# A change to a kernel

A Trainium2 kernel in raw Bass. Each change is traced through the code before it is run; then its result is given, and at the end why.

## The inputs

From the reference program:

~~~python
kernel_name = 'mk_decoder_preln_d1_seqx_r4_48fa4e'
~~~

The reference program's inputs, by name, type and shape:

~~~text
x: float32 [32, 256, 256]
ctx_1024: float32 [32, 256, 256]
mask_BxS_ik0: int32 [32, 256]
L0_attn_Wq: float32 [256, 1024]
L0_attn_Wk: float32 [256, 1024]
L0_attn_Wv: float32 [256, 1024]
L0_attn_Wo: float32 [1024, 256]
L0_xattn_Wq: float32 [256, 1024]
L0_xattn_Wkv: float32 [256, 2048]
L0_xattn_Wout: float32 [1024, 256]
L0_xattn_bout: float32 [256]
L0_ffn_Wg: float32 [256, 8]
L0_ffn_We: float32 [8, 256, 256]
L0_ffn_be: float32 [8, 256]
~~~

## The kernel

This version passes the check below. Parts that the changes do not touch are left out, as marked.

~~~python
from contextlib import ExitStack
import numpy as np
import concourse.bass as bass
from concourse import mybir
F32 = mybir.dt.float32
F32R = mybir.dt.float32r
I32 = mybir.dt.int32
U32 = mybir.dt.uint32
ALU = mybir.AluOpType
ACT = mybir.ActivationFunctionType
AX = mybir.AxisListType
B, T, D = 32, 256, 256
H, HD = 16, 64
E = 8
P = 128
NT = T // P
NC = D // P
HG = 4
GW = HG * HD
NG = H // HG
# ... lines 21 to 25 left out
SLOTS = 36
DRAIN = (16, 20)
P_BUFS = 3
GATE_STEPS = 8
STATS = 4
def head_in(s):
    off, s = divmod(s, SLOTS)
    if DRAIN[0] <= s < DRAIN[1]:
        return None
    return off, (s if s < DRAIN[0] else s - (DRAIN[1] - DRAIN[0])), s
def meets_values(s):
    if s % SLOTS == DRAIN[0] + 1:
        return head_in(s - 3)
    if s % 2 or s % SLOTS == DRAIN[0] + 2:
        return None
    return head_in(s - 4)
def projects(s):
    if s % SLOTS == DRAIN[0] + 2:
# ... lines 44 to 65 stand in the diff
    ctx = ExitStack()
    with ctx:
        def sb(name, shape, dt=F32):
            return ctx.enter_context(nc.sbuf_tensor(name, shape, dt))
        class Signal:
            def __init__(self, name, per, step=1):
                self.sem = ctx.enter_context(nc.semaphore(name))
                self.per, self.step = per, step
            def at(self, b, off, k):
                value = b * (self.per * self.step) + (off * self.per + k) * self.step
                return max(value, 0) if isinstance(b, int) else value
        w_hi = sb("w_hi", [P, 8, NC * H * HD], F32R)
        w_lo = sb("w_lo", [P, 8, NC * H * HD], F32R)
        we_hi = sb("we_hi", [P, NC, E * D], F32R)
        we_lo = sb("we_lo", [P, NC, E * D], F32R)
        wg_f = sb("wg_f", [P, NC, E])
        wg_hi = sb("wg_hi", [P, NC, E], F32R)
# ... lines 83 to 90 left out
        x_in = sb("x_in", [P, NT, D])
        x1 = sb("x1", [P, NT, D])
        xn = sb("xn", [P, NT, D])
        ctx_in = xn[:]
# ... lines 95 to 99 left out
        gatesT, bout_sb = rope_b[0:E, 0, 0:T], rope_b[:, 1, 0:D]
        q_both = sb("q_both", [P, 2, HG, T], F32R)
        k_both = sb("k_both", [P, 2, HG, T], F32R)
# ... lines 103 to 111 left out
        mask_i = sb("mask_i", [P, NT], I32)
# ... lines 113 to 127 left out
        g_val = sb("g_val", [P, NT, 2])
        g_first = sb("g_first", [P, NT, E])
        g_second = sb("g_second", [P, NT, E])
        gates = sb("gates", [P, NT, E])
        waiter = sb("waiter", [P, 1])
        def bank(name):
            return ctx.enter_context(nc.psum_tensor(name, [P, 512], F32))
        score_ps = [bank(f"score_ps{i}") for i in range(2)]
        pT_ps = [bank(f"pT_ps{i}") for i in range(2)]
        unit_ps = [bank(f"unit_ps{i}") for i in range(2)]
        oT_ps = bank("oT_ps")
        wo_ps = bank("wo_ps")
        stage_in = [ctx.enter_context(nc.semaphore(f"stage_in{i}")) for i in range(P_BUFS + 2)]
        small_in = ctx.enter_context(nc.semaphore("small_in"))
        stage_hi = ctx.enter_context(nc.semaphore("stage_hi"))
        stage_done = ctx.enter_context(nc.semaphore("stage_done"))
        wg_split = ctx.enter_context(nc.semaphore("wg_split"))
# ... lines 145 to 150 stand in the diff
        scored = Signal("scored", NH)
        probs_turned = Signal("probs_turned", NH)
        pv_done = Signal("pv_done", NH // 2)
        wo_done = Signal("wo_done", 2 * NG)
        qk_projected = Signal("qk_projected", 2 * NG)
        v_projected = Signal("v_projected", 2 * NG)
        q_turned = Signal("q_turned", 2 * NG)
        k_turned = Signal("k_turned", 2 * NG)
        ctx_turned = Signal("ctx_turned", 1)
        xs_turned = Signal("xs_turned", 2)
        xf_turned = Signal("xf_turned", 1)
        logits_done = Signal("logits_done", 1)
        gates_turned = Signal("gates_turned", 1)
        bias_done = Signal("bias_done", 1)
        expert_done = Signal("expert_done", E)
        exp_done = Signal("exp_done", NH)
        pT_ready = Signal("pT_ready", NH)
        q_hi_ready = Signal("q_hi_ready", 2 * NG)
        k_hi_ready = Signal("k_hi_ready", 2 * NG)
        ctx_hi_ready = Signal("ctx_hi_ready", 1)
        xs_hi_ready = Signal("xs_hi_ready", 2)
        xf_hi_ready = Signal("xf_hi_ready", 1)
        oT_hi_ready = Signal("oT_hi_ready", 2 * NG)
        v_ready = Signal("v_ready", 2 * NG)
        gate_exp = Signal("gate_exp", 1)
        max_found = Signal("max_found", H)
        max_ready = Signal("max_ready", NH)
# ... lines 178 to 184 stand in the diff
        oT_ready = Signal("oT_ready", 2 * NG)
        resid_done = [Signal(f"resid_done{i}", 1) for i in range(2)]
        x_moved = Signal("x_moved", 1)
        mask_ready = Signal("mask_ready", 1)
        ln_step = [Signal(f"ln_step{i}", 3) for i in range(3)]
        ln_out = [Signal(f"ln_out{i}", 1) for i in range(3)]
        gate_max = Signal("gate_max", 1)
        gate_step = Signal("gate_step", GATE_STEPS)
        gatesT_ready = Signal("gatesT_ready", 1)
        bias_added = Signal("bias_added", 1)
        expert_added = Signal("expert_added", 2 * E)
        inv_ready = Signal("inv_ready", NH)
        probs_ready = Signal("probs_ready", NH)
        roped = Signal("roped", 2 * NG)
        rope_step = Signal("rope_step", 2 * NG)
        rstd_ready = [Signal(f"rstd_ready{i}", 1) for i in range(3)]
        def exists(b, off):
            return not isinstance(b, int) or 0 <= b + off < B
        def read_signal(kind, g):
            return {"QP": (rope_split, 2 * g + 1), "KP": (rope_split, 2 * g + 2), "V": (v_ready, g + 1),
                    "QT": (q_ready, g + 1), "KT": (k_ready, g + 1), "CT": (ctx_ready, 1),
                    "L1": (xs_ready, 1), "L2": (xs_ready, 2), "L3": (xf_ready, 1), "LG": (gate_exp, 1),
                    "GT": (gatesT_ready, 1), "BI": (bias_added, 1), "EX": (expert_added, 2 * g + 2)}[kind]
        def bank_before(b, at):
            prev, back = at - 1, 0
# ... lines 210 to 223 stand in the diff
            return ps[i * HD:(i + 1) * HD, :].rearrange("p (c n) -> p c n", c=2)
        def head_half(both, g, i, at):
            return both[at * HD:(at + 1) * HD, g % 2, :, :].rearrange("p (c i) n -> p i c n", i=2)[:, i]
        def flat(ap):
            return ap.rearrange("p a n -> p (a n)")
        def pieces(hi, lo):
            return ((lo[0], hi[1]), (hi[0], lo[1]), (hi[0], hi[1]))
        stages = [probs[:, i, :, :].rearrange("p a n -> p (a n)") for i in range(P_BUFS)] + \
                 [pT[:, i, :, :].rearrange("p a n -> p (a n)") for i in range(2)]
        def stage_list():
            out = []
            for m, (w, c0) in enumerate(((sq_d, 0), (sk_d, 0), (sv_d, 0), (so_d, None), (cq_d, 0),
                                         (ckv_d, 0), (ckv_d, H * HD), (co_d, None))):
                for j in range(4):
                    if c0 is None:
                        src = w[2 * j * P:(2 * j + 2) * P, :].rearrange("(c p) n -> p c n", p=P)
                    else:
# ... lines 241 to 247 left out
            return out
        STAGES = stage_list()
        def bodies(engine, body):
            body(-1)
            body(0)
            with engine.Fori(1, B - 1) as b:
                body(b)
            body(B - 1)
            body(B)
        block = ctx.enter_context(nc.Block())
        @block.sync
        def _(sp):
            for j, (src, _, _) in enumerate(STAGES):
                slot = j % len(stages)
                if j >= len(stages):
                    sp.wait_ge(stage_done, j - len(stages) + 1)
                dst = stages[slot]
# ... lines 265 to 288 stand in the diff
        def _(pe):
            pe.wait_ge(stage_done, len(STAGES))
            pe.wait_ge(wg_split, 2)
            pe.wait_ge(consts, 4)
            def token_major(ps, src_hi, src_lo, m, g):
                for t in range(NT):
                    n = 0
                    for c in range(NC):
                        for a, w in pieces((src_hi, w_hi), (src_lo, w_lo)):
                            cols = c * H * HD + g * GW
                            last = nc.tensor.matmul(ps[:, t * GW:(t + 1) * GW], a[:, c, t * P:(t + 1) * P],
                                                    w[:, m, cols:cols + GW], start=n == 0, stop=n == 3 * NC - 1)
                            n += 1
                return last
            def dim_major(ps, src_hi, src_lo, m, g):
                for j in range(2):
                    n = 0
# ... lines 306 to 326 left out
            def unit(b, s, n, kind, g, off):
                at = unit_bank(s, n)
                ps = unit_ps[at % 2]
                before, boff, k = bank_before(b, at)
                pe.wait_ge(before.sem, before.at(b, boff, k))
                if kind in ("QP", "KP"):
                    pe.wait_ge(xs_ready.sem, xs_ready.at(b, off, 1))
                    token_major(ps, xs_hi, xs_lo, 0 if kind == "QP" else 1, g).then_inc(qk_projected.sem, 1)
                elif kind == "V" and g < NG:
                    pe.wait_ge(xs_ready.sem, xs_ready.at(b, off, 1))
                    token_major(ps, xs_hi, xs_lo, 2, g).then_inc(v_projected.sem, 1)
                elif kind == "V":
                    pe.wait_ge(ctx_ready.sem, ctx_ready.at(b, off, 1))
                    token_major(ps, ct_hi, ct_lo, 6, g - NG).then_inc(v_projected.sem, 1)
                elif kind == "QT" and g < NG:
                    pe.wait_ge(roped.sem, roped.at(b, off, 2 * g + 1))
                    turn(ps, rope_a).then_inc(q_turned.sem, 1)
                elif kind == "KT" and g < NG:
                    pe.wait_ge(roped.sem, roped.at(b, off, 2 * g + 2))
                    turn(ps, rope_a).then_inc(k_turned.sem, 1)
                elif kind == "QT":
                    pe.wait_ge(xs_ready.sem, xs_ready.at(b, off, 2))
                    dim_major(ps, xs_hi, xs_lo, 4, g - NG).then_inc(q_turned.sem, 1)
                elif kind == "KT":
                    pe.wait_ge(ctx_ready.sem, ctx_ready.at(b, off, 1))
                    dim_major(ps, ct_hi, ct_lo, 5, g - NG).then_inc(k_turned.sem, 1)
                elif kind == "CT":
                    pe.wait_ge(ctx_loaded.sem, ctx_loaded.at(b, off, 1))
                    turn(ps, ctx_in).then_inc(ctx_turned.sem, 1)
                elif kind in ("L1", "L2"):
                    i = 0 if kind == "L1" else 1
                    pe.wait_ge(ln_out[i].sem, ln_out[i].at(b, off, 1))
                    turn(ps, xn).then_inc(xs_turned.sem, 1)
                elif kind == "L3":
                    pe.wait_ge(ln_out[2].sem, ln_out[2].at(b, off, 1))
                    turn(ps, xn).then_inc(xf_turned.sem, 1)
                elif kind == "LG":
# ... lines 364 to 367 left out
                elif kind == "GT":
# ... lines 369 to 371 left out
                    last.then_inc(gates_turned.sem, 1)
                elif kind == "BI":
                    pe.wait_ge(gatesT_ready.sem, gatesT_ready.at(b, off, 1))
                    for t in range(NT):
                        last = nc.tensor.matmul(ps[:, t * D:(t + 1) * D], gatesT[:, t * P:(t + 1) * P],
                                                be_sb, start=True, stop=True)
                    last.then_inc(bias_done.sem, 1)
                else:
                    j, t = divmod(g, NT)
                    tile_product(ps[:], t, we_hi, we_lo, 2 * j * D, 2 * D).then_inc(expert_done.sem, 1)
            def scores(b, s, h):
                g, hl = divmod(h, HG)
                back = next(head_in(s - i) for i in (2, 4, 6, 8) if head_in(s - i))
                read = exp_done if back[1] < H else max_ready
                pe.wait_ge(read.sem, read.at(b, back[0], back[1] + 1))
                if hl == 0:
                    pe.wait_ge(q_ready.sem, q_ready.at(b, 0, g + 1))
                    pe.wait_ge(k_ready.sem, k_ready.at(b, 0, g + 1))
                    if g >= NG:
                        pe.wait_ge(k_copied.sem, k_copied.at(b, 0, g - NG + 1))
                r, c = HD * (hl % 2), hl // 2
                for t in range(NT):
                    ps = score_ps[s % 2][:, t * T:(t + 1) * T]
                    cols = slice(t * P, (t + 1) * P)
                    if g < NG:
                        own = slice(r, r + HD)
                        q_hi, q_lo = q_both[own, g % 2, c, cols], q_both[own, g % 2, 2 + c, cols]
                        k_hi = k_both[own, g % 2, c, :]
                        products = ((q_hi, k_lo[own, g % 2, c, :]), (q_lo, k_hi), (q_hi, k_hi))
                    else:
                        products = ((q_both[r:r + HD, g % 2, hl, cols], k_lo[r:r + HD, g % 2, c, :]),
                                    (q_both[:, g % 2, hl, cols], k_both[:, g % 2, hl, :]))
                    for i, (q, k) in enumerate(products):
                        last = nc.tensor.matmul(ps, q, k, start=i == 0, stop=i == len(products) - 1)
                last.then_inc(scored.sem, 1)
            def turn_probs(b, s):
                off, h, hs = head_in(s - 2)
                if not exists(b, off):
                    return
# ... lines 411 to 418 left out
            def values(b, s):
                off, h, hs = meets_values(s)
                if not exists(b, off):
# ... lines 422 to 435 left out
            def project(b, s):
                off, h, _ = projects(s)
                if not exists(b, off):
# ... lines 439 to 442 left out
                if g == NG:
                    pe.wait_ge(resid_done[0].sem, resid_done[0].at(b, off, 1))
                pe.wait_ge(oT_ready.sem, oT_ready.at(b, off, g + 1))
                m = 3 if g < NG else 7
                gg = g % NG
                for t in range(NT):
                    for c in range(2):
                        for i, (o, w) in enumerate(pieces((oT_hi, w_hi), (oT_lo, w_lo))):
                            cols = (2 * gg + c) * D
                            last = nc.tensor.matmul(wo_ps[:, t * D:(t + 1) * D], o[:, c, t * P:(t + 1) * P],
                                                    w[:, m, cols:cols + D],
                                                    start=gg == 0 and t == 0 and c == 0 and i == 0,
                                                    stop=gg == NG - 1 and c == 1 and i == 2,
                                                    skip_group_check=True)
                last.then_inc(wo_done.sem, 1)
            def body(b):
                for s in range(SLOTS):
                    if head_in(s) and exists(b, 0):
                        scores(b, s, head_in(s)[1])
                    if meets_values(s) and s != DRAIN[0] + 1:
# ... lines 463 to 469 stand in the diff
                            project(b, s)
                    if s == DRAIN[0] + 1:
                        values(b, s)
                    if projects(s) and s != DRAIN[0] + 2:
                        project(b, s)
            bodies(pe, body)
        @block.scalar
        def _(act):
            for dst, src in ((wg_f[:], wg_d.rearrange("(c p) e -> p c e", p=P)), (be_sb, be_d),
                             (iota_sb[:], iota_d),
                             (cos_sb[:], cos_d), (sin_sb[:], sin_d)):
                act.dma_start(dst, src).then_inc(small_in, 16)
            for j, (_, hi, _) in enumerate(STAGES):
                act.wait_ge(stage_in[j % len(stages)], 16 * (j // len(stages) + 1))
                nc.scalar.activation(hi, stages[j % len(stages)], ACT.Copy).then_inc(stage_hi, 1)
            act.wait_ge(small_in, 80)
            nc.scalar.activation(wg_hi[:], wg_f[:], ACT.Copy).then_inc(wg_split, 1)
            act.wait_ge(stage_done, len(STAGES))
            def unit(b, ps, kind, g, off):
                if kind == "V":
                    act.wait_ge(v_projected.sem, v_projected.at(b, off, g + 1))
                    act.wait_ge(pv_done.sem, pv_done.at(b, off if g > 1 else off - 1, 2 * ((g - 2) % (2 * NG)) + 2))
                    nc.scalar.activation(flat(v_sb[:, g % 2, :, :]), ps, ACT.Copy).then_inc(v_ready.sem, 1)
                elif kind == "QT":
                    act.wait_ge(q_turned.sem, q_turned.at(b, off, g + 1))
                    if g < NG:
                        last = nc.scalar.activation(flat(q_both[:, g % 2, 0:2, :]), ps, ACT.Copy, scale=SCALE)
                    else:
                        for i in range(2):
                            last = nc.scalar.activation(head_half(q_both, g, i, i), half_of(ps, i), ACT.Copy,
                                                        scale=SCALE)
                    last.then_inc(q_hi_ready.sem, 1)
                elif kind == "KT":
                    act.wait_ge(k_turned.sem, k_turned.at(b, off, g + 1))
                    if g < NG:
                        last = nc.scalar.activation(flat(k_both[:, g % 2, 0:2, :]), ps, ACT.Copy)
                    else:
                        for i in range(2):
                            last = nc.scalar.activation(head_half(k_both, g, i, i), half_of(ps, i), ACT.Copy)
                    last.then_inc(k_hi_ready.sem, 1)
                elif kind == "CT":
                    act.wait_ge(ctx_turned.sem, ctx_turned.at(b, off, 1))
                    nc.scalar.activation(flat(ct_hi[:]), ps, ACT.Copy).then_inc(ctx_hi_ready.sem, 1)
                elif kind in ("L1", "L2"):
                    act.wait_ge(xs_turned.sem, xs_turned.at(b, off, 1 if kind == "L1" else 2))
                    nc.scalar.activation(flat(xs_hi[:]), ps, ACT.Copy).then_inc(xs_hi_ready.sem, 1)
                elif kind == "L3":
                    act.wait_ge(xf_turned.sem, xf_turned.at(b, off, 1))
                    nc.scalar.activation(flat(xf_hi[:]), ps, ACT.Copy).then_inc(xf_hi_ready.sem, 1)
                elif kind == "LG":
                    act.wait_ge(gate_max.sem, gate_max.at(b, off, 1))
                    for t in range(NT):
                        last = nc.scalar.activation(g_exp[:, t, :], ps[:, t * E:(t + 1) * E], ACT.Exp,
                                                    bias=g_nmax[:, t:t + 1], accum_out=g_sum[:, t:t + 1])
                    last.then_inc(gate_exp.sem, 1)
            def pT_out(b, s):
                off, h, _ = head_in(s - 2)
                if not exists(b, off):
# ... lines 528 to 530 left out
                act.wait_ge(probs_turned.sem, probs_turned.at(b, off, h + 1))
                nc.scalar.activation(flat(pT[:, s % 2, :, :]), pT_ps[s % 2][:], ACT.Copy).then_inc(pT_ready.sem, 1)
            def exponentials(b, s, h):
                back = next(head_in(s - i) for i in (3, 6, 9) if head_in(s - i))
                act.wait_ge(probs_turned.sem, probs_turned.at(b, back[0], back[1] + 1))
                act.wait_ge(max_ready.sem, max_ready.at(b, 0, h + 1))
                for t in range(NT):
                    dst = probs[:, s % P_BUFS, t, :]
                    src = score_ps[s % 2][:, t * T:(t + 1) * T] if h < H else dst
                    last = nc.scalar.activation(dst, src, ACT.Exp, bias=neg_max[:, h % STATS, t:t + 1],
                                                accum_out=row_sum[:, h % STATS, t:t + 1])
                last.then_inc(exp_done.sem, 1)
            def oT_out(b, s):
                off, h, _ = meets_values(s)
                act.wait_ge(pv_done.sem, pv_done.at(b, off, h // 2 + 1))
                nc.scalar.activation(flat(oT_hi[:]), oT_ps[:], ACT.Copy).then_inc(oT_hi_ready.sem, 1)
            def body(b):
# ... lines 548 to 555 stand in the diff
                    early = s % 2 == 0 and here and here[1] < H
                    if early and exists(b, 0):
                        exponentials(b, s, here[1])
                    if head_in(s - 2):
# ... lines 560 to 570 stand in the diff
            bodies(act, body)
        @block.vector
        def _(dve):
            for j, (_, hi, lo) in enumerate(STAGES):
                dve.wait_ge(stage_hi, j + 1)
                nc.vector.tensor_tensor(lo, stages[j % len(stages)], hi.bitcast(F32),
                                        ALU.subtract).then_inc(stage_done, 1)
            dve.wait_ge(wg_split, 1)
            nc.vector.tensor_tensor(wg_lo[:], wg_f[:], wg_hi[:].bitcast(F32),
                                    ALU.subtract).then_inc(wg_split, 1)
            dve.wait_ge(small_in, 80)
            def carry_wait():
                nc.vector.memset(waiter[:], 0.0)
            def layer_norm_stats(b, off, i, src):
                for t in range(NT):
                    last = nc.vector.bn_stats(bn[:, i, t, :], src[:, t, :])
                last.then_inc(ln_step[i].sem, 1)
# ... lines 588 to 617 left out
            def gate_table(b, off):
# ... lines 619 to 625 left out
                for t in range(NT):
                    for i, one_hot in enumerate((g_first, g_second)):
# ... lines 628 to 632 left out
            def row_maximum(b, s, h):
# ... lines 634 to 641 left out
                if h == H:
                    dve.wait_ge(mask_ready.sem, mask_ready.at(b, 0, 1))
# ... lines 644 to 653 left out
            def rope_products(ps):
                halves = ps.rearrange("p (t h n) -> p t h n", t=NT, h=2 * HG)
                for dst, table in ((rope_a, cos_sb), (rope_b, sin_sb)):
                    last = nc.vector.tensor_tensor(dst[:].rearrange("p t (h n) -> p t h n", h=2 * HG), halves,
                                                   table[:].unsqueeze(2).to_broadcast([P, NT, 2 * HG, HALF]),
                                                   ALU.mult)
                return last
            def unit(b, ps, kind, g, off):
                if kind == "QP":
                    dve.wait_ge(qk_projected.sem, qk_projected.at(b, off, 2 * g + 1))
                    dve.wait_ge(k_turned.sem, k_turned.at(b, off if g else off - 1, g if g else NG))
                    rope_products(ps).then_inc(rope_split.sem, 1)
                elif kind == "KP":
# ... lines 667 to 669 left out
                elif kind == "QT":
                    dve.wait_ge(q_hi_ready.sem, q_hi_ready.at(b, off, g + 1))
                    if g < NG:
                        last = nc.vector.scalar_tensor_tensor(flat(q_both[:, g % 2, 2:4, :]), ps, SCALE,
                                                              flat(q_both[:, g % 2, 0:2, :]).bitcast(F32),
                                                              ALU.mult, ALU.subtract)
                    else:
                        for i in range(2):
                            last = nc.vector.scalar_tensor_tensor(
                                head_half(q_both, g, i, 1 - i), half_of(ps, i), SCALE,
                                head_half(q_both, g, i, i).bitcast(F32), ALU.mult, ALU.subtract)
                    last.then_inc(q_ready.sem, 1)
                elif kind == "KT":
                    dve.wait_ge(k_hi_ready.sem, k_hi_ready.at(b, off, g + 1))
                    if g < NG:
                        low_part(k_lo[:, g % 2, :, :], ps, k_both[:, g % 2, 0:2, :]).then_inc(k_ready.sem, 1)
                    else:
                        for i in range(2):
# ... lines 688 to 697 stand in the diff
                elif kind in ("L1", "L2"):
                    dve.wait_ge(xs_hi_ready.sem, xs_hi_ready.at(b, off, 1 if kind == "L1" else 2))
                    low_part(xs_lo[:], ps, xs_hi[:]).then_inc(xs_ready.sem, 1)
                elif kind == "L3":
                    dve.wait_ge(xf_hi_ready.sem, xf_hi_ready.at(b, off, 1))
                    low_part(xf_lo[:], ps, xf_hi[:]).then_inc(xf_ready.sem, 1)
                elif kind == "LG":
                    dve.wait_ge(logits_done.sem, logits_done.at(b, off, 1))
                    nc.vector.tensor_reduce(g_nmax[:], ps[:, 0:NT * E].rearrange("p (t n) -> p t n", t=NT),
                                            AX.X, ALU.max, negate=True).then_inc(gate_max.sem, 1)
                elif kind == "GT":
                    dve.wait_ge(gates_turned.sem, gates_turned.at(b, off, 1))
                    if exists(b, off + 1):
                        dve.wait_ge(roped.sem, roped.at(b, off + 1, 2 * NG))
                    nc.vector.tensor_copy(gatesT, ps[0:E, 0:T]).then_inc(gatesT_ready.sem, 1)
                elif kind == "BI":
                    dve.wait_ge(bias_done.sem, bias_done.at(b, off, 1))
                    dve.wait_ge(expert_added.sem, expert_added.at(b, off, 2 * E))
                    nc.vector.tensor_tensor(flat(x1[:]), ps, flat(x1[:]), ALU.add).then_inc(bias_added.sem, 1)
                elif kind == "EX":
# ... lines 718 to 726 left out
            def add_expert(ps, e, t):
                i = e % 2
                return nc.vector.scalar_tensor_tensor(x1[:, t, :], ps[:, i * D:(i + 1) * D], gates[:, t, e:e + 1],
                                                      x1[:, t, :], ALU.mult, ALU.add)
            def residual(b, off, i):
                dve.wait_ge(wo_done.sem, wo_done.at(b, off, NG * (i + 1)))
                x = (x_in, x1)[i]
                if i == 0:
                    dve.wait_ge(x_loaded.sem, x_loaded.at(b, off, 1))
                nc.vector.tensor_tensor(x[:], wo_ps[:].rearrange("p (t n) -> p t n", t=NT),
                                                         x[:], ALU.add).then_inc(resid_done[i].sem, 1)
                dve.wait_ge(resid_done[i].sem, resid_done[i].at(b, off, 1))
            def oT_low(b, s):
                off, h, _ = meets_values(s)
                g = h // HG
                dve.wait_ge(oT_hi_ready.sem, oT_hi_ready.at(b, off, g + 1))
                nc.vector.tensor_tensor(flat(oT_lo[:]), oT_ps[:], flat(oT_hi[:]).bitcast(F32),
                                        ALU.subtract).then_inc(oT_ready.sem, 1)
            def body(b):
                for s in range(SLOTS):
# ... lines 747 to 793 stand in the diff
        @block.gpsimd
        def _(pool):
            nc.gpsimd.memset(neg_half[:], -0.5).then_inc(consts, 1)
            nc.gpsimd.memset(minus_one[:], -1.0).then_inc(consts, 1)
            nc.gpsimd.memset(ident[:], 0.0).then_inc(consts, 1)
            pool.wait_ge(consts, 3)
            nc.gpsimd.affine_select(out=ident[:], in_=ident[:], compare_op=ALU.not_equal, fill=1.0, base=0,
                                    pattern=[[-1, P]], channel_multiplier=1).then_inc(consts, 1)
            def standard_deviation(b, off, i):
                pool.wait_ge(ln_step[i].sem, ln_step[i].at(b, off, 3))
                nc.gpsimd.tensor_tensor(rstd[:, i, :], var_eps[:, i, :], neg_half[:],
                                        ALU.pow).then_inc(rstd_ready[i].sem, 1)
            def body(b):
                for s in range(SLOTS):
                    summed = head_in(s - 1)
                    if summed and exists(b, summed[0]):
                        off, h, hs = summed
                        inv = inv_sum[:, h % STATS, :]
                        pool.wait_ge(exp_done.sem, exp_done.at(b, off, h + 1))
                        nc.gpsimd.tensor_tensor(inv, row_sum[:, h % STATS, :], minus_one[:], ALU.pow).then_inc(inv_ready.sem, 1)
                        pool.wait_ge(inv_ready.sem, inv_ready.at(b, off, h + 1))
                        weights = probs[:, hs % P_BUFS, :, :]
# ... lines 816 to 822 stand in the diff
                            a = rope_a[:].rearrange("p t (h e n) -> p (t h) e n", h=HG, e=2)
                            r = rope_b[:].rearrange("p t (h e n) -> p (t h) e n", h=HG, e=2)
                            nc.gpsimd.tensor_tensor(a[:, :, 0, :], a[:, :, 0, :], r[:, :, 1, :],
# ... lines 826 to 836 stand in the diff
    pos = np.arange(T, dtype=np.float32)
    i = np.arange(HALF, dtype=np.float32)
    cos, sin = [], []
    for scale in (1.0, 4.0, 16.0):
        freqs = (np.float32(1.0) / np.float32(10000.0 * scale) ** (np.float32(2.0) * i / np.float32(HD)))
        ang = pos[:, None] * freqs[None, :].astype(np.float32)
        cos.append(np.cos(ang))
        sin.append(np.sin(ang))
    cos = np.mean(np.stack(cos), 0, dtype=np.float32)
    sin = np.mean(np.stack(sin), 0, dtype=np.float32)
    def by_partition(a):
        return np.ascontiguousarray(a.reshape(NT, P, HALF).transpose(1, 0, 2), np.float32)
    return by_partition(cos), by_partition(sin)
def kernel(**inputs):
    import concourse.bacc as bacc
    from concourse.bass_utils import run_bass_kernel_spmd as run
# ... lines 853 to 856 left out
    arrays = {
        "x": inputs["x"], "ctx": inputs["ctx_1024"],
        "mask": np.asarray(inputs["mask_BxS_ik0"]).reshape(B, NT, P).transpose(0, 2, 1),
# ... lines 860 to 876 left out
~~~

## The check

Each version is built for the chip and then run in the instruction-level simulator with its race detector on. The run must end, and the outputs must be finite and agree with the reference within bounds. A version can fail by a data race, a semaphore race, a deadlock, NaN or inf, wrong values, a read of memory that it has not written, or a refusal by the build. The simulator fills memory that was never written with NaN and refuses most reads of bytes that still belong to an earlier tile.

## Change 1, to the kernel above

~~~diff
--- before.py
+++ after.py
@@ -44,22 +44,57 @@
         return head_in(s - 4)
     pair = meets_values(s - 1)
     return pair if pair and pair[1] % HG == 2 and s % SLOTS != DRAIN[0] + 2 else None
-UNITS = {s: [] for s in range(SLOTS)}
-for _s, _u in (
-        (0, ("QT", 1, 0)), (0, ("KP", 1, 0)), (1, ("V", 1, 0)), (2, ("KT", 1, 0)),
-        (2, ("QP", 2, 0)), (4, ("QT", 2, 0)), (4, ("KP", 2, 0)), (5, ("V", 2, 0)), (6, ("KT", 2, 0)),
-        (6, ("QP", 3, 0)), (8, ("QT", 3, 0)), (8, ("KP", 3, 0)), (10, ("KT", 3, 0)),
-        (7, ("L3", 0, -1)), (9, ("LG", 0, -1)), (9, ("V", 3, 0)), (17, ("GT", 0, -1)),
-        (12, ("EX", 0, -1)), (13, ("EX", 1, -1)), (16, ("EX", 2, -1)), (16, ("EX", 3, -1)),
-        (17, ("EX", 4, -1)),
-        (11, ("CT", 0, 0)), (18, ("KT", 4, 0)), (18, ("EX", 5, -1)), (18, ("KT", 5, 0)), (18, ("V", 4, 0)),
-        (19, ("L2", 0, 0)), (19, ("EX", 6, -1)), (19, ("QT", 4, 0)), (19, ("V", 5, 0)),
-        (20, ("EX", 7, -1)), (21, ("QT", 5, 0)), (22, ("BI", 0, -1)),
-        (24, ("KT", 6, 0)), (25, ("QT", 6, 0)), (26, ("V", 6, 0)),
-        (28, ("KT", 7, 0)), (29, ("QT", 7, 0)), (30, ("V", 7, 0)),
-        (29, ("L1", 0, 1)), (30, ("QP", 0, 1)), (32, ("QT", 0, 1)), (32, ("KP", 0, 1)),
-        (33, ("V", 0, 1)), (34, ("KT", 0, 1)), (34, ("QP", 1, 1))):
-    UNITS[_s] += [_u]
+TABLE = (
+    (0, "QT", 1, 0, False),
+    (0, "KP", 1, 0, False),
+    (1, "V", 1, 0, True),
+    (2, "KT", 1, 0, False),
+    (2, "QP", 2, 0, False),
+    (4, "QT", 2, 0, False),
+    (4, "KP", 2, 0, False),
+    (5, "V", 2, 0, True),
+    (6, "KT", 2, 0, False),
+    (6, "QP", 3, 0, False),
+    (7, "L3", 0, -1, False),
+    (8, "QT", 3, 0, False),
+    (8, "KP", 3, 0, False),
+    (9, "LG", 0, -1, False),
+    (9, "V", 3, 0, True),
+    (10, "KT", 3, 0, False),
+    (11, "CT", 0, 0, False),
+    (12, "EX", 0, -1, False),
+    (13, "KT", 4, 0, False),
+    (14, "EX", 1, -1, False),
+    (16, "KT", 5, 0, False),
+    (16, "EX", 2, -1, False),
+    (17, "EX", 3, -1, False),
+    (17, "GT", 0, -1, False),
+    (18, "EX", 4, -1, False),
+    (18, "V", 4, 0, False),
+    (18, "V", 5, 0, False),
+    (19, "L2", 0, 0, False),
+    (19, "EX", 5, -1, False),
+    (19, "QT", 4, 0, False),
+    (19, "EX", 6, -1, False),
+    (20, "EX", 7, -1, False),
+    (21, "QT", 5, 0, True),
+    (22, "BI", 0, -1, False),
+    (24, "KT", 6, 0, True),
+    (25, "QT", 6, 0, True),
+    (26, "V", 6, 0, False),
+    (28, "QT", 7, 0, True),
+    (29, "KT", 7, 0, False),
+    (29, "L1", 0, 1, False),
+    (30, "QP", 0, 1, False),
+    (30, "V", 7, 0, False),
+    (32, "QT", 0, 1, False),
+    (32, "KP", 0, 1, False),
+    (33, "V", 0, 1, True),
+    (34, "KT", 0, 1, False),
+    (34, "QP", 1, 1, False),
+)
+AT = {"statistics 3": 3, "norm 3": 5, "gate weights": 10, "gate table": 11, "mask": 17, "statistics 2": [18, 0], "norm 2": [18, 1], "x to x1": 24, "statistics 1": 27, "norm 1": 28}
+UNITS = {s: [u[1:] for u in TABLE if u[0] == s] for s in range(SLOTS)}
 FLAT = [u for s in range(SLOTS) for u in UNITS[s]]
 def layer(nc, x_d, ctx_d, mask_d, sq_d, sk_d, sv_d, so_d, cq_d, ckv_d, co_d, bout_d, wg_d, we_d,
           be_d, cos_d, sin_d, iota_d, out_d):
@@ -145,6 +180,7 @@
         consts = ctx.enter_context(nc.semaphore("consts"))
         x_loaded = Signal("x_loaded", 1, 16)
         bout_loaded = Signal("bout_loaded", 1, 16)
+        k_copied = Signal("k_copied", NG, 32)
         ctx_loaded = Signal("ctx_loaded", 1, 16)
         mask_loaded = Signal("mask_loaded", 1, 16)
         stored = Signal("stored", 1, 16)
@@ -178,7 +214,6 @@
         rope_split = Signal("rope_split", 2 * NG)
         q_ready = Signal("q_ready", 2 * NG)
         k_ready = Signal("k_ready", 2 * NG)
-        k_copied = Signal("k_copied", NG)
         ctx_ready = Signal("ctx_ready", 1)
         xs_ready = Signal("xs_ready", 2)
         xf_ready = Signal("xf_ready", 1)
@@ -210,14 +245,12 @@
             while back > -2:
                 if prev < 0:
                     prev, back = len(FLAT) - 1, back - 1
-                kind, g, off = FLAT[prev]
+                kind, g, off, _ = FLAT[prev]
                 if prev % 2 == at % 2 and exists(b, off + back):
                     signal, k = read_signal(kind, g)
                     return signal, off + back, k
                 prev -= 1
             return stored, -1, 0
-        def early_values(kind, s):
-            return kind == "V" and s % 4 == 1
         def unit_bank(s, n):
             return sum(len(UNITS[i]) for i in range(s)) + n
         def half_of(ps, i):
@@ -265,24 +298,37 @@
                 if len(src.shape) == 3:
                     dst = dst.rearrange("p (c n) -> p c n", c=2)
                 sp.dma_start(dst, src).then_inc(stage_in[slot], 16)
+            def copy_k(b, g):
+                sp.wait_ge(k_hi_ready.sem, k_hi_ready.at(b, 0, g + 1))
+                for i in range(2):
+                    sp.dma_start(head_half(k_both, g, i, 1 - i).bitcast(F32),
+                                 head_half(k_both, g, i, i).bitcast(F32)).then_inc(k_copied.sem, 16)
             def body(b):
-                if exists(b, 0):
-                    if exists(b, -1):
-                        sp.wait_ge(xf_turned.sem, xf_turned.at(b, -1, 1))
-                    else:
-                        sp.wait_ge(xs_turned.sem, xs_turned.at(b, 0, 1))
-                    sp.dma_start(ctx_in, ctx_d[b].rearrange("(t p) d -> p t d", p=P)).then_inc(ctx_loaded.sem, 16)
-                    sp.wait_ge(roped.sem, roped.at(b, 0, 2 * NG))
-                    sp.dma_start(bout_sb, bout_d.partition_broadcast(P)).then_inc(bout_loaded.sem, 16)
-                if exists(b, 1):
-                    sp.wait_ge(mask_ready.sem, mask_ready.at(b, 0, 1))
-                    sp.dma_start(mask_i[:], mask_d[b + 1]).then_inc(mask_loaded.sem, 16)
-                if exists(b, -1):
-                    sp.wait_ge(bias_added.sem, bias_added.at(b, -1, 1))
-                    sp.dma_start(out_d[b - 1].rearrange("(t p) d -> p t d", p=P), x1[:]).then_inc(stored.sem, 16)
-                if exists(b, 1):
-                    sp.wait_ge(x_moved.sem, x_moved.at(b, 0, 1))
-                    sp.dma_start(x_in[:], x_d[b + 1].rearrange("(t p) d -> p t d", p=P)).then_inc(x_loaded.sem, 16)
+                for s in range(SLOTS):
+                    for kind, g, off, _ in UNITS[s]:
+                        if kind == "KT" and g >= NG and exists(b, 0):
+                            copy_k(b, g)
+                        if kind == "L3" and exists(b, 0):
+                            if exists(b, -1):
+                                sp.wait_ge(xf_turned.sem, xf_turned.at(b, -1, 1))
+                            else:
+                                sp.wait_ge(xs_turned.sem, xs_turned.at(b, 0, 1))
+                            sp.dma_start(ctx_in, ctx_d[b].rearrange("(t p) d -> p t d", p=P)) \
+                                .then_inc(ctx_loaded.sem, 16)
+                        if kind == "KT" and g == NG - 1 and exists(b, 0):
+                            sp.wait_ge(roped.sem, roped.at(b, 0, 2 * NG))
+                            sp.dma_start(bout_sb, bout_d.partition_broadcast(P)).then_inc(bout_loaded.sem, 16)
+                        if kind == "BI" and exists(b, -1):
+                            sp.wait_ge(bias_added.sem, bias_added.at(b, -1, 1))
+                            sp.dma_start(out_d[b - 1].rearrange("(t p) d -> p t d", p=P), x1[:]) \
+                                .then_inc(stored.sem, 16)
+                    if s == AT["mask"] and exists(b, 1):
+                        sp.wait_ge(mask_ready.sem, mask_ready.at(b, 0, 1))
+                        sp.dma_start(mask_i[:], mask_d[b + 1]).then_inc(mask_loaded.sem, 16)
+                    if s == AT["x to x1"] and exists(b, 1):
+                        sp.wait_ge(x_moved.sem, x_moved.at(b, 0, 1))
+                        sp.dma_start(x_in[:], x_d[b + 1].rearrange("(t p) d -> p t d", p=P)) \
+                            .then_inc(x_loaded.sem, 16)
             bodies(sp, body)
             sp.wait_ge(stored.sem, 16 * B)
         @block.tensor
@@ -463,7 +509,7 @@
                         values(b, s)
                     if head_in(s - 2):
                         turn_probs(b, s)
-                    for n, (kind, g, off) in enumerate(UNITS[s]):
+                    for n, (kind, g, off, _) in enumerate(UNITS[s]):
                         if exists(b, off):
                             unit(b, s, n, kind, g, off)
                         if s == DRAIN[0] + 2 and n == 0:
@@ -548,8 +594,8 @@
                 for s in range(SLOTS):
                     here, pair = head_in(s), meets_values(s)
                     group_ends = pair and pair[1] % HG == 2 and exists(b, pair[0])
-                    for n, (kind, g, off) in enumerate(UNITS.get(s - 1, ())):
-                        if exists(b, off) and early_values(kind, s - 1):
+                    for n, (kind, g, off, late) in enumerate(UNITS.get(s - 1, ())):
+                        if exists(b, off) and late and kind == "V":
                             unit(b, unit_ps[unit_bank(s - 1, n) % 2][:], kind, g, off)
                     if group_ends and s != DRAIN[0] + 1:
                         oT_out(b, s)
@@ -560,11 +606,11 @@
                         pT_out(b, s)
                     first = not early and UNITS[s] and UNITS[s][0][0] in ("QT", "KT") and UNITS[s][0][1] < NG
                     if first and exists(b, UNITS[s][0][2]):
-                        unit(b, unit_ps[unit_bank(s, 0) % 2][:], *UNITS[s][0])
+                        unit(b, unit_ps[unit_bank(s, 0) % 2][:], *UNITS[s][0][:3])
                     if here and not early and exists(b, 0):
                         exponentials(b, s, here[1])
-                    for n, (kind, g, off) in enumerate(UNITS[s]):
-                        if exists(b, off) and not early_values(kind, s) and not (first and n == 0):
+                    for n, (kind, g, off, late) in enumerate(UNITS[s]):
+                        if exists(b, off) and not (late and kind == "V") and not (first and n == 0):
                             unit(b, unit_ps[unit_bank(s, n) % 2][:], kind, g, off)
                     if group_ends and s == DRAIN[0] + 1:
                         oT_out(b, s)
@@ -688,10 +734,6 @@
                             last = nc.vector.tensor_tensor(k_lo[i * HD:(i + 1) * HD, g % 2, :, :], half_of(ps, i),
                                                            head_half(k_both, g, i, i).bitcast(F32), ALU.subtract)
                         last.then_inc(k_ready.sem, 1)
-                        for i in range(2):
-                            last = nc.vector.tensor_copy(head_half(k_both, g, i, 1 - i),
-                                                         head_half(k_both, g, i, i).bitcast(F32))
-                        last.then_inc(k_copied.sem, 1)
                 elif kind == "CT":
                     dve.wait_ge(ctx_hi_ready.sem, ctx_hi_ready.at(b, off, 1))
                     low_part(ct_lo[:], ps, ct_hi[:]).then_inc(ctx_ready.sem, 1)
@@ -747,47 +789,50 @@
                     here = head_in(s)
                     if here and exists(b, 0):
                         row_maximum(b, s, here[1])
+                    for n, (kind, g, off, late) in enumerate(UNITS.get(s - 1, ())):
+                        if exists(b, off) and late:
+                            unit(b, unit_ps[unit_bank(s - 1, n) % 2][:], kind, g, off)
                     pair = meets_values(s)
                     group_ends = pair and pair[1] % HG == 2 and exists(b, pair[0])
                     if group_ends and s != DRAIN[0] + 1:
                         oT_low(b, s)
-                    if s == 5 and exists(b, -1):
+                    if s == AT["norm 3"] and exists(b, -1):
                         if exists(b, 0):
                             dve.wait_ge(xs_turned.sem, xs_turned.at(b, 0, 1))
                         else:
                             dve.wait_ge(xs_turned.sem, xs_turned.at(b, -1, 2))
                         layer_norm_apply(b, -1, 2, x1)
-                    if s == 28 and exists(b, 1):
+                    if s == AT["norm 1"] and exists(b, 1):
                         dve.wait_ge(xs_turned.sem, xs_turned.at(b, 0, 2))
                         layer_norm_apply(b, 1, 0, x_in)
-                    for n, (kind, g, off) in enumerate(UNITS[s]):
-                        if exists(b, off):
+                    for n, (kind, g, off, late) in enumerate(UNITS[s]):
+                        if exists(b, off) and not late:
                             unit(b, unit_ps[unit_bank(s, n) % 2][:], kind, g, off)
-                        if s == 18 and n == 0 and exists(b, 0):
+                        if s == AT["statistics 2"][0] and n == AT["statistics 2"][1] and exists(b, 0):
                             residual(b, 0, 0)
                             layer_norm_stats(b, 0, 1, x_in)
-                        if s == 18 and n == 1 and exists(b, 0):
+                        if s == AT["norm 2"][0] and n == AT["norm 2"][1] and exists(b, 0):
                             dve.wait_ge(ctx_turned.sem, ctx_turned.at(b, 0, 1))
                             layer_norm_apply(b, 0, 1, x_in)
                     if group_ends and s == DRAIN[0] + 1:
                         oT_low(b, s)
-                    if s == 10 and exists(b, -1):
+                    if s == AT["gate weights"] and exists(b, -1):
                         gate_weights(b, -1)
-                    if s == 11 and exists(b, -1):
+                    if s == AT["gate table"] and exists(b, -1):
                         gate_table(b, -1)
-                    if s == 17 and exists(b, 0):
+                    if s == AT["mask"] and exists(b, 0):
                         dve.wait_ge(mask_loaded.sem, mask_loaded.at(b, 0, 1))
                         nc.vector.tensor_scalar(mask_add[:], mask_i[:], -1.0, MASK_NEG,
                                                 ALU.add, ALU.mult).then_inc(mask_ready.sem, 1)
-                    if s == 3 and exists(b, -1):
+                    if s == AT["statistics 3"] and exists(b, -1):
                         residual(b, -1, 1)
                         layer_norm_stats(b, -1, 2, x1)
-                    if s == 25 and exists(b, 0):
+                    if s == AT["x to x1"] and exists(b, 0):
                         dve.wait_ge(stored.sem, stored.at(b, -1, 1))
                         dve.wait_ge(bout_loaded.sem, bout_loaded.at(b, 0, 1))
                         nc.vector.tensor_tensor(x1[:], x_in[:], bout_sb.unsqueeze(1).to_broadcast([P, NT, D]),
                                                 ALU.add).then_inc(x_moved.sem, 1)
-                    if s == 27 and exists(b, 1):
+                    if s == AT["statistics 1"] and exists(b, 1):
                         dve.wait_ge(x_loaded.sem, x_loaded.at(b, 1, 1))
                         layer_norm_stats(b, 1, 0, x_in)
             bodies(dve, body)
@@ -816,7 +861,7 @@
                         nc.gpsimd.tensor_tensor(
                             weights, weights, inv.unsqueeze(2).to_broadcast([P, NT, T]),
                             ALU.mult).then_inc(probs_ready.sem, 1)
-                    for kind, g, off in UNITS.get(s - 1, ()):
+                    for kind, g, off, _ in UNITS.get(s - 1, ()):
                         if kind in ("QP", "KP") and exists(b, off):
                             k = 2 * g + (1 if kind == "QP" else 2)
                             pool.wait_ge(rope_split.sem, rope_split.at(b, off, k))
@@ -826,11 +871,11 @@
                                                     ALU.subtract)
                             nc.gpsimd.tensor_tensor(a[:, :, 1, :], a[:, :, 1, :], r[:, :, 0, :],
                                                     ALU.add).then_inc(roped.sem, 1)
-                    if s == 18 and exists(b, 0):
+                    if s == AT["norm 2"][0] and exists(b, 0):
                         standard_deviation(b, 0, 1)
-                    if s == 3 and exists(b, -1):
+                    if s == AT["statistics 3"] and exists(b, -1):
                         standard_deviation(b, -1, 2)
-                    if s == 27 and exists(b, 1):
+                    if s == AT["statistics 1"] and exists(b, 1):
                         standard_deviation(b, 1, 0)
             bodies(pool, body)
 def rotary_tables():
~~~

### Trace

1. The hunks, in order.
 - UNITS becomes TABLE with a fifth field `late`; several units move slot. AT names vector/pool/sync positions.
 - `k_copied` becomes `Signal("k_copied", NG, 32)`, and `early_values` goes.
 - sync: `copy_k` issues two DMAs per cross K group, and the other loads and stores are spread over the slots.
 - pe, act, pool: unpacking of four fields; act tests `late and kind == "V"`.
 - vector: the copies of `k_both` go, late units run at s+1 after `row_maximum`, and "x to x1" moves from 25 to 24.

2. Semaphore counts of k_copied. Two DMAs of 16 give 32 per group, `per` is NG=4, so `at(b, 0, g-NG+1)` is b*128+(g-3)*32. For b=0, g=4 the value is 32; for g=7 it is 128. The full 32 means both DMAs landed. Can group 5's increments meet group 4's wait? The Trainium skill (DMA page) says two DMAs in flight on one semaphore can satisfy a smaller wait early. Here the two halves of one group are awaited together at 32, but group 5's copies are issued on the same queue after waiting only `k_hi_ready` for g=5, not on group 4's completion. So the question is whether group 5's DMAs can be in flight before the wait for 32 passes.

3. Timing of KT 5 against group 4's copy. KT 4 stands at slot 13, KT 5 at slot 16. `copy_k(b, 4)` waits `k_hi_ready` >= b*8+5, then issues two DMAs. `copy_k(b, 5)` waits b*8+6. Pe's wait on `k_copied` >= 32 is in `scores` at `hl == 0` of head 16. `head_in`: slots 0..15 are heads 0..15, 16..19 none, slot 20 is head 16. So that wait stands at slot 20, after KT 5 (slot 16) in pe order. Nothing printed makes act's KT 5 output wait for group 4's copy: the act KT branch waits only `q_turned`-style signals, here `k_turned`. So when pe reaches slot 20, up to four DMAs can be outstanding, and 32 can be met by 16+8+8 from three of them. The wait of 32 can therefore be met by different increments, unless an order exists.

4. Is there an order through something else? For KT 6 (slot 24): `copy_k(b, 6)` needs `k_hi_ready` b*8+7. Head 20 (g=5) is at slot 24, waiting for 64; `scores` runs first in pe's slot body, so KT 6's matmul follows the wait for 64 and no group 6 increment can precede it. For KT 7 at slot 29: head 24 (g=6) is at slot 28 and waits 96 first; so group 7 follows it. Head 28 is at slot 32 and waits 128; the next KT with g>=NG is slot 13 of b+1, after it. Only groups 4 and 5 overlap.

5. Sync's queue between the two copies. In sync's loop from slot 13 to slot 16 the FLAT units are KT4, EX1, KT5; no DMA wait comes between except `k_hi_ready`. Sync does not wait on `k_copied` anywhere in the printed lines. "CT" and "L3" branches stand earlier (slot 7). So no completion of group 4 is demanded before group 5 is issued. Could a consumer chain do it? KT 5's bank order: `bank_before` waits the reader two units earlier of the same parity, at most `k_ready` of KT 4, which vector increments after `k_lo`, before and without the copy. So the order is absent.

6. Would the race checker report it? The first increment of group 5 and the wait of 32 are unordered: pe reaches that wait at slot 20 after KT 5's matmul, while both pairs of DMAs can be in flight. Even within one group, the two DMAs share one semaphore but are waited on together, which is sound. The wait of 32 being met by a mix is exactly the hazard described in step 2. Its consequence would be reading `k_both[:, 0, hl, cols]` before the copy lands. In practice group 4's pair likely lands slots earlier, so values may be right while the semaphore stays ambiguous.

7. The passing code's single-step `k_copied` came from vector, in order, so it had no such ambiguity. Other DMA signals: `ctx_loaded`, `bout_loaded`, `x_loaded`, `mask_loaded` have one DMA per trip, each issue following a consumer of the earlier load: `x_moved` follows `x_loaded`, `mask_ready` follows `mask_loaded`. `stored` is waited by x to x1 before the next `bias_added`.

8. The copy's legality and overwrite. The source is partitions i*64.. and the destination is the other 64, both bitcast to F32, so no cast is involved and the queue is SP. The skill takes SBUF partitions from dim 0, which `head_half` keeps at 64. Does g=6's K overwrite slot 0 while group 4's copy reads it? KT 6 (pe slot 24) follows the wait for 64 at its head. Does the next trip's KT 0 (slot 34) hit slot 0 of `k_both`, copied for g=6? Head 24's wait of 96 at slot 28 comes before it. KT 4's act write at slot 13 into slot 0 of `k_both` meets g=2 heads 8..11, scored at slots 8..11, before KT 4's matmul on pe; ordered. KT 5 at 16 meets g=3 heads 12..15, scored by slot 15; ordered.

9. Could sync deadlock? At slot 7 it waits `xf_turned` of L3 (b-1), produced at pe slot 7. At slot 10, `roped` 8 comes from KP 3, slot 8. At KT 4, `k_hi_ready` needs `ct` from CT at slot 11, whose `ctx_loaded` was issued earlier. At slot 17 the mask wait depends on `mask_loaded` of b, issued last trip. At 22 `bias_added`; at 24 `x_moved` needs `stored` of b-1, issued at 22, and `bout_loaded`, issued at 10. At slot 24 `copy_k` 6 precedes the x load, needing act's KT 6, pe slot 24 after the 64 wait, already issued. No cycle appears.

10. Late vector units: QT 5 at 21 runs at vector slot 22, before head 20's scores at 24; KT 6 at 24 runs at 25, QT 6 at 26, QT 7 at 29, with heads 24 at 28 and 28 at 32. `row_maximum` of s+1 needs only `scored` of s+1, whose pe `scores` precedes units of s+1. Pe's BI at 22 needs a bank reader already queued. V late agrees with act's old `s % 4 == 1` choice for 1, 5, 9, 33. These close.

11. Weighing: deadlock and operand faults close on printed lines. The unordered thing is the wait of 32 on `k_copied`, which group 5's DMA increments can also meet, since KT 5 is issued before head 16 and sync never awaits group 4's copy. It holds on each trip that scores group 4. The forecast is a semaphore race, met at the first item.

Verdict before the run: it fails with a semaphore race (chance of passing: 14 in 100).

### Result

The version failed with a semaphore race.

~~~text
SemaphoreRace: PE (I-861) waits for semaphore $112 k_copied >= 32, which can be met by SP (I-136) (incremented it to 16), SP (I-137) (incremented it to 32) and also by SP (I-139) (incremented it to 48), SP (I-140) (incremented it to 64): on hardware the wait may pass after either.
~~~

## Trying a fix

Step 3 found it: PE's I-861 is head 16's wait for 32; I-136 and I-137 copy group 4, I-139 and I-140 group 5. This repair orders each pair after the counted one; `copy_k` is the shared place.

~~~diff
--- before.py
+++ after.py
@@ -301,4 +301,5 @@
             def copy_k(b, g):
                 sp.wait_ge(k_hi_ready.sem, k_hi_ready.at(b, 0, g + 1))
+                sp.wait_ge(k_copied.sem, k_copied.at(b, 0, g - NG))
                 for i in range(2):
                     sp.dma_start(head_half(k_both, g, i, 1 - i).bitcast(F32),
~~~

Group 5's copies are issued only after `k_copied` reaches 32 (plus 128 per trip), which group 4's two full increments alone can meet, so they are ordered after everything that head 16's wait counts. Group 4 waits for the earlier trip's total, zero at trip 0. The new wait needs only DMAs already issued, so no cycle arises. The remaining risk is a second fault among the moved units or in left-out lines. Chance of passing: 84 in 100.

The patched version passed the check.

The run confirms the forecast; the patched version was not run on a chip. The patch cures the fault: group 5's copies are issued only once group 4's have landed. It gives up the overlap of those two groups' copies, and sync's later issues stand behind that wait. For groups 6 and 7 it adds little, since PE's waits at heads 20 and 24 already come before KT 6 and KT 7. No other printed signal needs the same mending.

## Why change 1 failed

A wait must not be satisfiable by two sets of increments unless the later set is ordered after the wait or after the increments that it counted. The message states the first half. The Trainium skill's DMA page gives the reason for two DMAs in flight on one semaphore: the later one's early engine completions can fill the earlier one's count, and it records stale reads on trn2 from such sharing. No run here showed a stale K in this kernel.

In the passing kernel one vector `tensor_copy` increment per group came in queue order.

The trace in hindsight. The forecast was right, by the real cause. Steps 3 to 5 decided it: KT 5 at slot 16 precedes the wait at slot 20, and the same-parity unit before KT 5 (index 20) is KT 4 (index 18). The message confirms steps 2 and 6.

Step 5 is false in '"CT" and "L3" branches stand earlier (slot 7)': sync has no CT branch, and CT stands at slot 11.

Step 6 misquotes the operand that `scores` reads: it is `k_both[:, g % 2, hl, :]`; `cols` slices only `q_both`.

Step 10 is false in "needs only `scored`": at head 16 the printed `if h == H` branch of `row_maximum` also waits on `mask_ready`, which vector itself posts earlier, at slot 17. Most other lines of `row_maximum` are left out. The patched version's pass agrees with the closings of steps 8 to 10.

To carry over. When an engine's in-order copies become DMAs on one counting semaphore, check whether a later group's DMAs can be issued before the earlier group's wait has passed and before its copies have landed. If so, the count no longer shows which copies have landed.
